# A change to a kernel

A Trainium2 kernel in raw Bass. Each change is traced through the code before it is run; then its result is given, and at the end why.

## The inputs

From the reference program:

~~~python
kernel_name = 'mk_gnn_resnorm_d2_gnn_r16_2f83c0'
~~~

The reference program's inputs, by name, type and shape:

~~~text
x: float32 [2500, 128]
src: int32 [82500]
dst: int32 [82500]
edge_attr_100: float32 [82500, 100]
edge_weight: float32 [82500]
L0_gnn_mlp_w1: float32 [6, 100, 128]
L0_gnn_mlp_b1: float32 [6, 128]
L0_gnn_mlp_w2: float32 [6, 128, 128]
L0_gnn_mlp_b2: float32 [6, 128]
L0_gnn_conv_w1: float32 [6, 128, 128]
L0_gnn_conv_w2: float32 [6, 128, 128]
L0_gnn_conv_b2: float32 [6, 128]
L0_gnn_lin_w: float32 [6, 128, 128]
L0_gnn_lin_b: float32 [6, 128]
L1_gnn_W1: float32 [3, 128, 128]
L1_gnn_b1: float32 [3, 128]
L1_gnn_W2: float32 [3, 128, 128]
L1_gnn_b2: float32 [3, 128]
L1_gnn_eps: float32 [3]
~~~

## The kernel

This version passes the check below. Parts that the changes do not touch are left out, as marked.

~~~python
import concourse.bass as bass
from concourse import mybir
from contextlib import ExitStack
import math
P = 128
N = 2500
E = 82500
F = 128
G = 100
L0 = 6
L1 = 3
TPG = 4
GE = TPG * P
S = 6
U = 18
Q = U // S
NG = -(-E // GE)
NIT = NG // U
assert NG % U == 0 and U % S == 0
EP = NG * GE
WIN = 32
KMAX = N // WIN + 1
CH = 512
NCH = -(-N // CH)
NP = NCH * CH
START_MAX = N
NCOL = N + WIN
NB = NP // P
# ... lines 29 to 34 stand in the diff
CUTOFF = 10.0
LN2 = math.log(2.0)
XCLAMP = 40.0
LN_EPS = 1e-5
EW_W1, EW_W2, EW_B1, EW_N = 0, F, 2 * F, 2 * F + 1
# ... lines 40 to 50 stand in the diff
        def psum(name, n):
            return [ctx.enter_context(nc.psum_tensor(f"{name}{i}", [P, 512], f32)) for i in range(n)]
        def sem(name):
            return ctx.enter_context(nc.semaphore(name))
        def slot_sems(name, n=S):
            return [sem(f"{name}{i}") for i in range(n)]
        hT = sb("hT", [P, NP])
        aggT = sb("aggT", [P, NP])
        ident = sb("ident", [P, P])
# ... lines 60 to 68 stand in the diff
        b2_rest = sb("b2_rest", [1, 2, F])
        b2_flat = sb("b2_flat", [1, 3, F], bf16)
        b2_parts = sb("b2_parts", [3, GE], bf16)
        node_w = sb("node_w", [P, NW_N])
        cb2_ln2 = sb("cb2_ln2", [P, 1])
# ... lines 74 to 77 left out
        base_f = sb("base_f", [P, NG])
        base_i = sb("base_i", [P, NG], i32)
        span_max = sb("span_max", [P, 1])
# ... lines 81 to 83 left out
        counts = sb("counts", [P, NB + 1, NCOL], bf16)
        src_f = sb("src_f", [P, NG * TPG])
        scratch = counts[:, :, :].rearrange("p b n -> p (b n)").bitcast(f32)
# ... lines 87 to 92 stand in the diff
        ones_mat = sb("ones_mat", [P, P], bf16)
        rel_count = sb("rel_count", [P, BT])
# ... lines 95 to 98 left out
        attr = attr_buf[0:G]
        xT = attr_buf[:, 0:NCH, :].rearrange("p c n -> p (c n)")
        idx = sb("idx", [P, S, TPG], i32)
        rows = sb("rows", [P, S, GE])
        stage = rows[:, 0:NCH, :]
        rel_now = sb("rel_now", [P, U * TPG])
        cut_now = sb("cut_now", [P, U * TPG])
        win_now = sb("win_now", [P, WIN])
# ... lines 107 to 112 stand in the diff
        onehot = sb("onehot", [P, 2, HB * TPG, WIN])
        msg_flat = msg[:, :, :].rearrange("p b n -> p (b n)").bitcast(bf16)
        hi, mid, lo = parts = [src_hot[:, 0, :], src_hot[:, 1, :], msg_flat[:, 0:NP]]
        ps_h, ps_w, ps_a = (psum(name, 2) for name in ("ps_h", "ps_w", "ps_a"))
# ... lines 117 to 130 stand in the diff
                                                            ("mm2_", "msg_", "hot_", "agg_", "add_"))
        equal_done = slot_sems("equal_")
        exp_done = slot_sems("exp_")
        slices_set, win_set, count_slices = sem("slices_set"), sem("win_set"), sem("count_slices")
        tile_hot, tile_counted = slot_sems("tile_hot", TPG), slot_sems("tile_counted", TPG)
        count_added = sem("count_added")
        counts_ready = sem("counts_ready")
        hi_done, mid_done, lo_done, agg_sum, agg_in = (sem(s) for s in
            ("hi_done", "mid_done", "lo_done", "agg_sum", "agg_in"))
# ... lines 140 to 152 stand in the diff
        class Uses:
            def __init__(self, eng, n):
                self.eng, self.n, self.regs = eng, n, {}
# ... lines 156 to 160 left out
            def wait(self, sems, u):
                self.eng.wait_ge(sems[u % S], self.value(u))
            def wait_count(self, sem, j):
                self.eng.wait_ge(sem, self.value(j * S))
            def wait_dma(self, sems, u, dmas=1):
                self.eng.wait_ge(sems[u % S], self.value(u, 16 * dmas, 0))
        def reached(c):
# ... lines 168 to 173 stand in the diff
        block = ctx.enter_context(nc.Block())
        @block.sync
        def _(sp):
# ... lines 177 to 184 stand in the diff
                    with sp.Fori(0, NIT) as it:
                        uses = Uses(sp, layer * (K * NIT) + k * NIT + it)
                        for u in range(U):
                            g = it * U + u
                            uses.wait(msg_done, u - S)
                            sp.dma_start(idx[:, u % S, :], src_d[bass.ds(g, 1)].rearrange("a p t -> (a p) t")
                                         ).then_inc(idx_in[u % S], 16)
                            if with_attr:
                                uses.wait(mm1_done, u - S)
# ... lines 194 to 215 stand in the diff
                sp.wait_ge(gin_w_free, g + 1)
                sp.dma_start(gin_w[:, :], gin_w_d[bass.ds(g, 1)].rearrange("a p t -> (a p) t")
                             ).then_inc(gin_w_in, 16)
                with sp.If(most > COUNT_MAX):
                    edge_loads(L0 + g, False)
# ... lines 221 to 239 stand in the diff
                        for u in range(U):
                            uses.wait_dma(idx_in, u)
                            uses.wait(msg_done, u - S)
# ... lines 243 to 257 stand in the diff
                pe.sem_inc(s, 1)
            def project(c, m, copied):
                pe.wait_ge(proj_copied, copied)
                for j in range(CH // P):
                    mm = pe.matmul(ps_t[c % 2][:, j * P:(j + 1) * P], hT[:, c * CH + j * P:c * CH + (j + 1) * P],
                                   m, start=True, stop=True)
                mm.then_inc(proj_done, 1)
# ... lines 265 to 269 left out
            K = load_passes(pe)
            def aggregate(uses, u, source):
                uses.wait(hot_done, u - u % HB)
                uses.wait(add_done, u - 2)
                for t in range(TPG):
                    mm = pe.matmul(ps_a[u % 2][:, 0:WIN], source[:, t * F:(t + 1) * F], onehot[:, u // HB % 2, u % HB * TPG + t, :],
                                   start=(t == 0), stop=(t == TPG - 1))
                mm.then_inc(agg_done[u % S], 1)
            def count_tile(uses, q):
# ... lines 279 to 282 left out
                for b in range(NB + 1):
                    src_side = src_hot[:, q % 2, b * P:(b + 1) * P] if b < NB else ones_mat[:, :]
                    mm = pe.matmul(ps_c[:, b * WIN:(b + 1) * WIN], src_side, dst_hot[:, j % 2, t, :],
# ... lines 286 to 295 stand in the diff
                                pe.wait_ge(b2_in, layer * (16 * TPG) + 16 * TPG)
                            if i < U:
                                uses.wait_dma(attr_in, i)
                                uses.wait(ssp_done, i - 2)
# ... lines 300 to 302 left out
                            if 0 <= u < U:
# ... lines 304 to 306 left out
                                for t in range(TPG):
                                    mm = pe.matmul(ps_w[u % 2][:, t * F:(t + 1) * F], hid[:, u % 3, t * P:(t + 1) * P],
                                                   edge_w[:, EW_W2:EW_W2 + F], start=False, stop=(t == TPG - 1))
                                mm.then_inc(mm2_done[u % S], 1)
                            u = i - 4
                            if u >= 0:
                                uses.wait(msg_done, u)
# ... lines 314 to 338 stand in the diff
                        pe.wait_ge(ln_sum, r * NCH + c + 1)
                        if c >= 2:
# ... lines 341 to 353 left out
            with pe.Fori(0, L1) as g:
# ... lines 355 to 365 left out
                with pe.Else():
                    for c in range(NCH):
                        for r, done in enumerate((hi_done, mid_done, lo_done)):
                            for b in range(NB):
# ... lines 370 to 376 left out
                                mm = pe.matmul(ps_t[c % 2][:, 0:reached(c)], parts[r][:, b * P:(b + 1) * P],
# ... lines 378 to 395 left out
            for c in range(NCH):
                pe.wait_ge(ln_done, NCH + c + 1)
                project(c, ident[:, :], (L0 + L1 + 1) * NCH + c + 1)
# ... lines 399 to 442 stand in the diff
                        act.wait_ge(ln_dev, r * NCH + c + 1)
                        if c >= 2:
                            act.wait_ge(ln_var, r * NCH + c - 1)
                        act.activation(lg[:, c % 2, :], col(hT, c), ACT.Square).then_inc(ln_sq, 1)
# ... lines 447 to 454 left out
            most = load_most_edges(act)
# ... lines 456 to 462 stand in the diff
                        if c < NCH:
                            act.wait_ge(proj_done, (g + (L0 + 1)) * NCH + c + 1)
                            act.copy(col(hi, c), ps_t[c % 2]).then_inc(hi_done, 1)
# ... lines 466 to 472 stand in the diff
                                 ).then_inc(agg_in, 1)
                act.wait_ge(gin_w_in, g * 16 + 16)
                for c in range(NCH):
                    act.wait_ge(n_prod1, (g + L0) * NCH + c + 1)
                    if c >= 2:
                        act.wait_ge(n_prod2, (g + L0) * NCH + c - 1)
                    act.activation(hid[:, c % 2, :], ps_h[c % 2][:, :], ACT.Relu,
                                   bias=gin_w[:, GW_B1:GW_B1 + 1]).then_inc(n_act, 1)
            layer_norm(1)
            for c in range(NCH):
                done = (L0 + L1 + 1) * NCH + c
# ... lines 484 to 493 left out
            act.wait_ge(out_done, 16 * (NCH + (1 if N % P else 0)))
        @block.vector
# ... lines 496 to 503 stand in the diff
            dve.wait_ge(pre, 1)
            grouped = dst_f[:, :].rearrange("p (g t) -> p g t", t=TPG)
            dve.tensor_reduce(base_f[:, :], grouped, AX.X, ALU.min)
# ... lines 507 to 512 stand in the diff
            dve.tensor_copy(src_f[:, :], src_i).then_inc(pre, 1)
            dve.wait_ge(ends_reduced, 1)
            dve.tensor_scalar(base_f[:, :], ends_all[:, 0, :], -1.0, None, ALU.mult).then_inc(pre, 1)
            dve.tensor_tensor(span, ends_all[:, 0, :], ends_all[:, 1, :], ALU.add).then_inc(pre, 1)
# ... lines 517 to 520 left out
            dve.wait_ge(pre, 10)
            dve.tensor_scalar(span_s[:, :], span_i[:, :], WIN.bit_length() - 1, None, ALU.arith_shift_right
                              ).then_inc(pre, 1)
            dve.wait_ge(pre, 11)
# ... lines 525 to 542 stand in the diff
                        t[:, first:first + tiles].unsqueeze(2).broadcast_to([P, tiles, WIN]))
            def match(u, signal):
                win, dst = windows_of(rel_now, u * TPG, HB * TPG)
                dve.tensor_tensor(onehot[:, u // HB % 2, :, :], win, dst, ALU.is_equal).then_inc(signal[u % S], 1)
# ... lines 547 to 566 left out
            def count_hot(uses, q):
                before = q - 2
                uses.wait_count(tile_counted[before % TPG], before // TPG)
                if q % TPG == 0:
                    win, dst = windows_of(rel_count, q, TPG)
# ... lines 572 to 574 left out
            def add_counts(uses, j, b):
# ... lines 576 to 579 left out
                dve.tensor_tensor(window, window, ps_c.rearrange("p (b w) -> p b w", w=WIN), ALU.add
                                  ).then_inc(count_added, 1)
            def iteration_slices(it, n):
# ... lines 583 to 589 stand in the diff
                    rest = b2_row[:, :] if r == 0 else b2_rest[:, r - 1, :]
                    dve.tensor_copy(b2_flat[:, r, :], rest).then_inc(b2_split, 1)
                    if r < 2:
# ... lines 593 to 601 stand in the diff
                        dve.wait_ge(win_set, (layer * K + k) * 2 + 2)
                        uses = Uses(dve, n)
# ... lines 604 to 609 stand in the diff
                                dve.tensor_scalar(xc[:, i % 2, :], ps_h[i % 2][:, :], edge_w[:, EW_B1:EW_B1 + 1],
                                                  XCLAMP, ALU.add, ALU.min).then_inc(clamp_done[i % S], 1)
# ... lines 612 to 629 left out
                            if i in COUNT_STEP:
# ... lines 631 to 659 stand in the diff
                for c in range(NCH + 2):
# ... lines 661 to 664 left out
                    if c >= 2:
# ... lines 666 to 670 left out
                        if keep:
                            dve.wait_ge(ln_done, r * NCH + d + 1)
                            dve.tensor_copy(col(xT, d), col(hT, d)).then_inc(ln_keep, 1)
# ... lines 674 to 683 stand in the diff
            most = load_most_edges(dve)
            with dve.Fori(0, L1) as g:
                dve.wait_ge(gin_w_in, g * 16 + 16)
                dve.tensor_scalar(eps1[:, :], gin_w[:, GW_EPS:GW_EPS + 1], 1.0, None, ALU.add).then_inc(eps1_set, 1)
# ... lines 688 to 694 stand in the diff
                            dve.wait_ge(win_set, ((g + L0) * K + k) * 2 + 2)
                            uses = Uses(dve, n)
                            iteration_slices(it, n)
# ... lines 698 to 713 left out
                for c in range(NCH + 2):
# ... lines 715 to 721 left out
                    if c >= 2:
                        d = c - 2
                        dve.wait_ge(n_prod2, (g + L0) * NCH + d + 1)
                        dve.tensor_scalar(col(hT, d), ps_w[d % 2][:, :], gin_w[:, GW_B2:GW_B2 + 1], None, ALU.add
# ... lines 726 to 732 stand in the diff
           L1_gnn_W1, L1_gnn_b1, L1_gnn_W2, L1_gnn_b2, L1_gnn_eps):
    import numpy as np
# ... lines 735 to 742 left out
    xT = np.ascontiguousarray(padded(arr(x), NP).T)
    src_g = np.ascontiguousarray(padded(arr(src), EP).reshape(NG, TPG, P).transpose(0, 2, 1))
    src_c = by_column(padded(arr(src), EP))
# ... lines 746 to 759 stand in the diff
    ident = np.eye(P, dtype=np.float32)
# ... lines 761 to 767 stand in the diff
        args.append(nc.dram_tensor(f"in_{name}", a.shape, mybir.dt.from_np(a.dtype), kind="ExternalInput").ap())
    out = nc.dram_tensor("out", (N, F), mybir.dt.float32, kind="ExternalOutput").ap()
    gnn_program(nc, *args, out)
    return run_bass_kernel_spmd(nc, [arrays], core_ids=[0]).results[0]["out"]
~~~

## The check

Each version is built for the chip and then run in the instruction-level simulator with its race detector on. The run must end, and the outputs must be finite and agree with the reference within bounds. A version can fail by a data race, a semaphore race, a deadlock, NaN or inf, wrong values, a read of memory that it has not written, or a refusal by the build. The simulator fills memory that was never written with NaN and refuses most reads of bytes that still belong to an earlier tile.

## Change 1, to the kernel above

~~~diff
--- before.py
+++ after.py
@@ -29,6 +29,8 @@
 HB = 2
 BG = NG // (L0 * NIT)
 BT = BG * TPG
+EARLY_AT = [(c + 1) * CH * NIT // N + 1 for c in range(NCH - 1)]
+assert len(set(EARLY_AT)) == NCH - 1 and EARLY_AT[-1] < NIT
 assert S % HB == 0 and U % HB == 0
 assert BG * L0 * NIT == NG and BG == Q
 COUNT_MAX = 255
@@ -40,11 +42,11 @@
 NW_CW2, NW_LIN, NW_NEXT, NW_CB2, NW_LB, NW_N = 0, F, 2 * F, 3 * F, 3 * F + 1, 3 * F + 2
 GW_W1, GW_W2, GW_B1, GW_B2, GW_EPS, GW_N = 0, F, 2 * F, 2 * F + 1, 2 * F + 2, 2 * F + 3
 COUNT_STEP = {1 + q + 2 * (q // TPG): q for q in range(BT)}
-def gnn_program(nc, xT_d, src_d, srcc_d, dst_d, ew_d, attr_d, edge_w_d, b2_d, first_w_d, node_w_d, gin_w_d, ident_d, iota_d, out_d):
+def gnn_program(nc, xT_d, src_d, srcc_d, dst_d, plan_d, ew_d, attr_d, edge_w_d, b2_d, first_w_d, node_w_d, gin_w_d, ident_d, iota_d, out_d):
     f32, i32, bf16, i16 = mybir.dt.float32, mybir.dt.int32, mybir.dt.bfloat16, mybir.dt.int16
     ACT, ALU, AX = mybir.ActivationFunctionType, mybir.AluOpType, mybir.AxisListType
     RMAX = bass.bass_isa.ReduceOp.max
-    table_d = nc.dram_tensor("node_table", [NP, F], f32, kind="Internal").ap()
+    table_d = [nc.dram_tensor(f"node_table{i}", [NP, F], f32, kind="Internal").ap() for i in range(2)]
     with ExitStack() as ctx:
         def sb(name, shape, dt=f32):
             return ctx.enter_context(nc.sbuf_tensor(name, shape, dt))
@@ -60,9 +62,13 @@
         mean_mat = sb("mean_mat", [P, P])
         ones3 = sb("ones3", [3, P], bf16)
         iota = sb("iota", [P, NP], i16)
-        half = sb("half", [P, 1])
+        half_col = sb("half_col", [P, 1])
         half_pi = sb("half_pi", [P, 1])
         eps_col = sb("eps_col", [P, 1])
+        plan = sb("plan", [P, NG + NIT])
+        early_now = sb("early_now", [P, NIT], i32)
+        slack = sb("slack", [P, 1])
+        sorted_dst = sb("sorted_dst", [P, 1])
         edge_w = sb("edge_w", [P, EW_N])
         b1_ln2 = sb("b1_ln2", [P, 1])
         b2_row = sb("b2_row", [1, F])
@@ -87,6 +93,10 @@
         dst_i, src_i, len_raw, len_mask = (scratch[:, i * NG * TPG:(i + 1) * NG * TPG] for i in range(4))
         dst_i, src_i = dst_i.bitcast(i32), src_i.bitcast(i32)
         ends, ends_all, span = (scratch[:, (4 * TPG + 2 * i) * NG:(4 * TPG + min(2 * i + 2, 5)) * NG] for i in range(3))
+        TABLES, ALL = (4 * TPG + 5) * NG, (NB + 1) * NCOL // 2
+        CLEAR_ACT = TABLES + 2 * NP
+        CLEAR_DVE = CLEAR_ACT + 5000
+        CLEAR_POOL = CLEAR_DVE + 4800
         ends, ends_all = (t.rearrange("p (a g) -> p a g", a=2) for t in (ends, ends_all))
         src_hot = sb("src_hot", [P, 2, NP], bf16)
         dst_hot = sb("dst_hot", [P, 2, TPG, WIN], bf16)
@@ -107,6 +117,7 @@
         xc = sb("xc", [P, 2, GE])
         first_w = xc[:, 1, 0:F]
         ex = sb("ex", [P, 2, GE])
+        stage_one = ex[:, 0, :]
         lg = sb("lg", [P, 2, GE])
         hid = sb("hid", [P, 3, GE])
         msg = sb("msg", [P, 3, GE])
@@ -117,14 +128,17 @@
         ps_pair = ctx.enter_context(nc.psum_tensor("ps_pair", [P, 1024], f32))
         ps_t = [ps_pair[:, 0:512], ps_pair[:, 512:1024]]
         ps_c = ps_pair[:, 0:(NB + 1) * WIN]
-        dst_in, first_in, consts_in, consts_set = sem("dst_in"), sem("first_in"), sem("consts_in"), sem("consts_set")
+        dst_in, first_in, plan_in, consts_in, consts_set = (sem(s) for s in
+            ("dst_in", "first_in", "plan_in", "consts_in", "consts_set"))
         pre = sem("pre")
         ends_reduced, cosine_done, ready = sem("ends_reduced"), sem("cosine_done"), sem("ready")
         edge_w_in, node_w_in, gin_w_in = sem("edge_w_in"), sem("node_w_in"), sem("gin_w_in")
         b2_split, b2_in = sem("b2_split"), sem("b2_in")
-        node_w_free, gin_w_free = sem("node_w_free"), sem("gin_w_free")
+        gin_w_free = sem("gin_w_free")
         b1_set, cb2_set, eps1_set = sem("b1_set"), sem("cb2_set"), sem("eps1_set")
-        table_in = slot_sems("table_in", NCH)
+        table_in = sem("table_in")
+        early_set, act_cleared, pool_cleared, dve_cleared = (sem(s) for s in
+            ("early_set", "act_cleared", "pool_cleared", "dve_cleared"))
         attr_in, idx_in, rows_in = slot_sems("attr_in"), slot_sems("idx_in"), slot_sems("rows_in")
         mm1_done, clamp_done, log_done, ssp_done = (slot_sems(s) for s in ("mm1_", "clamp_", "log_", "ssp_"))
         mm2_done, msg_done, hot_done, agg_done, add_done = (slot_sems(s) for s in
@@ -140,13 +154,13 @@
         proj_done, proj_copied = sem("proj_done"), sem("proj_copied")
         n_prod1, n_clamp, n_exp, n_act, n_ssp, n_prod2 = (sem(s) for s in
             ("n_prod1", "n_clamp", "n_exp", "n_act", "n_ssp", "n_prod2"))
-        x_in = sem("x_in")
+        x_in, h_kept = sem("x_in"), sem("h_kept")
         h_done, agg_clear, z_done = sem("h_done"), sem("agg_clear"), sem("z_done")
         ln_sum, ln_mean, ln_dev, ln_sq, ln_var, ln_std, ln_inv, ln_done, ln_keep = (sem(s) for s in
             ("ln_sum", "ln_mean", "ln_dev", "ln_sq", "ln_var", "ln_std", "ln_inv", "ln_done", "ln_keep"))
         out_done = sem("out_done")
         gate = sem("gate")
-        table_rows = table_d.rearrange("(c j p) f -> c p j f", j=CH // P, p=P)
+        table_rows = [t.rearrange("(c j p) f -> c p j f", j=CH // P, p=P) for t in table_d]
         def load_passes(eng):
             eng.wait_ge(ready, 1)
             return eng.value_load(passes[0:1, 0:1], min_val=1, max_val=KMAX)
@@ -168,6 +182,8 @@
             return min(CH, NCOL - c * CH)
         def col(t, c):
             return t[:, c * CH:(c + 1) * CH]
+        def load_early(eng, it, least=0):
+            return eng.value_load(early_now[0:1, bass.ds(it, 1)], min_val=least, max_val=NCH - 1)
         def load_most_edges(eng):
             eng.wait_ge(counts_ready, 1)
             return eng.value_load(most_edges_i[0:1, 0:1], min_val=0, max_val=COUNT_MAX + 1)
@@ -177,8 +193,19 @@
             sp.dma_start(dst_i, dst_d).then_inc(dst_in, 16)
             sp.dma_start(first_w, first_w_d).then_inc(first_in, 16)
             sp.dma_start(hT[:, :], xT_d).then_inc(first_in, 16)
+            sp.dma_start(plan[:, :], plan_d).then_inc(plan_in, 16)
             for t, s in ((len_raw, ew_d), (src_i, srcc_d), (ident, ident_d), (iota, iota_d)):
                 sp.dma_start(t[:, :], s).then_inc(consts_in, 16)
+            def edge_weights(layer):
+                sp.dma_start(edge_w[:, :], edge_w_d[bass.ds(layer, 1)].rearrange("a p t -> (a p) t")
+                             ).then_inc(edge_w_in, 16)
+                sp.dma_start(b2_row[:, :], b2_d[bass.ds(layer, 1)].rearrange("a p t -> (a p) t")
+                             ).then_inc(edge_w_in, 16)
+                sp.wait_ge(b2_split, layer * 5 + 5)
+                for t in range(TPG):
+                    sp.dma_start(b2_parts[:, t * F:(t + 1) * F], b2_flat[0:1, :, :]).then_inc(b2_in, 16)
+            sp.dma_start(node_w[:, :], node_w_d[0]).then_inc(node_w_in, 16)
+            edge_weights(0)
             K = load_passes(sp)
             def edge_loads(layer, with_attr):
                 with sp.Fori(0, K) as k:
@@ -194,22 +221,12 @@
                                 sp.dma_start(attr[:, u % S, :], attr_d[bass.ds(g, 1)].rearrange("a p t -> (a p) t")
                                              ).then_inc(attr_in[u % S], 16)
             with sp.Fori(0, L0) as layer:
-                sp.wait_ge(add_done[(U - 1) % S], layer * (K * (NIT * Q)) + 1)
-                sp.dma_start(edge_w[:, :], edge_w_d[bass.ds(layer, 1)].rearrange("a p t -> (a p) t")
-                             ).then_inc(edge_w_in, 16)
-                sp.dma_start(b2_row[:, :], b2_d[bass.ds(layer, 1)].rearrange("a p t -> (a p) t")
-                             ).then_inc(edge_w_in, 16)
-                sp.wait_ge(b2_split, layer * 5 + 5)
-                for t in range(TPG):
-                    sp.dma_start(b2_parts[:, t * F:(t + 1) * F], b2_flat[0:1, :, :]).then_inc(b2_in, 16)
-                sp.wait_ge(node_w_free, layer + 1)
-                sp.wait_ge(proj_done, layer * NCH + NCH)
-                sp.dma_start(node_w[:, :], node_w_d[bass.ds(layer, 1)].rearrange("a p t -> (a p) t")
-                             ).then_inc(node_w_in, 16)
                 edge_loads(layer, True)
+                sp.wait_ge(add_done[(U - 1) % S], (layer + 1) * (K * (NIT * Q)) + 1)
+                edge_weights(layer + 1)
             sp.wait_ge(add_done[(U - 1) % S], L0 * (K * (NIT * Q)) + 1)
             sp.dma_start(xT, xT_d).then_inc(x_in, 16)
-            sp.wait_ge(node_w_free, L0 + 1)
+            sp.wait_ge(node_w_in, 16 * (L0 + 1))
             sp.wait_ge(proj_done, (L0 + 1) * NCH)
             most = load_most_edges(sp)
             with sp.Fori(0, L1) as g:
@@ -221,19 +238,20 @@
         @block.gpsimd
         def _(pool):
             pool.memset(half_pi[:, :], math.pi / 2).then_inc(consts_set, 1)
-            pool.memset(half[:, :], 0.5).then_inc(consts_set, 1)
+            pool.memset(half_col[:, :], 0.5).then_inc(consts_set, 1)
             pool.memset(ones3[:, :], 1.0).then_inc(consts_set, 1)
             pool.memset(ones_mat[:, :], 1.0).then_inc(consts_set, 1)
             pool.memset(mean_mat[:, :], 1.0 / F).then_inc(consts_set, 1)
             pool.memset(eps_col[:, :], LN_EPS).then_inc(consts_set, 1)
+            pool.memset(scratch[:, CLEAR_DVE:CLEAR_POOL], 0.0).then_inc(pool_cleared, 1)
             pool.wait_ge(pre, 3)
             pool.partition_all_reduce(ends_all[:, :, :].rearrange("p a g -> p (a g)"),
                                       ends[:, :, :].rearrange("p a g -> p (a g)"), P, RMAX).then_inc(ends_reduced, 1)
+            pool.memset(scratch[:, CLEAR_POOL:ALL], 0.0).then_inc(pool_cleared, 1)
             K = load_passes(pool)
-            def gather(layer, tables):
-                for c in range(NCH):
-                    pool.wait_ge(table_in[c], tables * 16)
-                    pool.sem_inc(gate, 1)
+            def gather(layer, tables, half):
+                pool.wait_ge(table_in, tables * (16 * NCH))
+                pool.sem_inc(gate, 1)
                 with pool.Fori(0, K) as k:
                     with pool.Fori(0, NIT) as it:
                         uses = Uses(pool, layer * (K * NIT) + k * NIT + it)
@@ -243,15 +261,17 @@
                             pool.sem_inc(gate, 1)
                             for t in range(TPG):
                                 pool.indirect_dma_start(
-                                    out=rows[:, u % S, t * F:(t + 1) * F], out_offset=None, in_=table_d[:, :],
+                                    out=rows[:, u % S, t * F:(t + 1) * F], out_offset=None, in_=table_d[half][:, :],
                                     in_offset=bass.IndirectOffsetOnAxis(ap=idx[:, u % S, t:t + 1], axis=0),
                                 ).then_inc(rows_in[u % S], 16)
-            with pool.Fori(0, L0) as layer:
-                gather(layer, layer + 1)
+            with pool.Fori(0, L0 // 2) as pair:
+                for half in range(2):
+                    layer = pool.snap(pair * 2 + half)
+                    gather(layer, layer + 1, half)
             most = load_most_edges(pool)
             with pool.If(most > COUNT_MAX):
                 with pool.Fori(L0, L0 + L1) as layer:
-                    gather(layer, layer + 2)
+                    gather(layer, layer + 2, 0)
         @block.tensor
         def _(pe):
             for s in mm1_done + mm2_done + agg_done + tile_counted:
@@ -286,10 +306,29 @@
                                    start=(t == 0 and b % (512 // WIN) == 0), stop=(t == TPG - 1),
                                    skip_group_check=True)
                 mm.then_inc(tile_counted[t], 1)
+            def node_chunk(start, done):
+                pe.matmul(ps_h[0][:, :], node_w[:, NW_CW2:NW_CW2 + F], aggT[:, bass.ds(start, CH)],
+                          start=True, stop=True).then_inc(n_prod1, 1)
+                pe.wait_ge(n_ssp, done)
+                pe.matmul(ps_w[0][:, :], node_w[:, NW_LIN:NW_LIN + F], hid[:, 0, :], start=True, stop=True
+                          ).then_inc(n_prod2, 1)
+                pe.wait_ge(h_done, done)
+                pe.wait_ge(proj_copied, done + (NCH + 1))
+                for j in range(CH // P):
+                    mm = pe.matmul(ps_t[0][:, j * P:(j + 1) * P], hid[:, 1, j * P:(j + 1) * P],
+                                   node_w[:, NW_NEXT:NW_NEXT + F], start=True, stop=True)
+                mm.then_inc(proj_done, 1)
+            pe.wait_ge(early_set, 1)
             with pe.Fori(0, L0) as layer:
                 with pe.Fori(0, K) as k:
                     with pe.Fori(0, NIT) as it:
                         uses = Uses(pe, layer * (K * NIT) + k * NIT + it)
+                        with pe.If(load_early(pe, it) > 0):
+                            early = load_early(pe, it, 1)
+                            start = pe.snap(early * CH - CH)
+                            pe.wait_ge(node_w_in, layer * 16 + 16)
+                            uses.wait(add_done, -1)
+                            node_chunk(start, layer * NCH + early)
                         for i in range(U + 4):
                             if i == 0:
                                 pe.wait_ge(edge_w_in, layer * 32 + 32)
@@ -314,25 +353,30 @@
                                 aggregate(uses, u, msg[:, u % 3, :])
                             if i - 1 in COUNT_STEP:
                                 count_tile(uses, COUNT_STEP[i - 1])
-                pe.wait_ge(node_w_in, layer * 16 + 16)
-                pe.wait_ge(add_done[(U - 1) % S], (layer + 1) * (K * (NIT * Q)) + 1)
-                for c in range(NCH + 2):
-                    if c < NCH:
-                        if c >= 2:
-                            pe.wait_ge(n_ssp, layer * NCH + c - 1)
-                        pe.matmul(ps_h[c % 2][:, :], node_w[:, NW_CW2:NW_CW2 + F], col(aggT, c),
-                                  start=True, stop=True).then_inc(n_prod1, 1)
-                    d = c - 1
-                    if 0 <= d < NCH:
-                        pe.wait_ge(n_ssp, layer * NCH + d + 1)
-                        if d >= 2:
-                            pe.wait_ge(h_done, layer * NCH + d - 1)
-                        pe.matmul(ps_w[d % 2][:, :], node_w[:, NW_LIN:NW_LIN + F], hid[:, d % 2, :],
-                                  start=True, stop=True).then_inc(n_prod2, 1)
-                    d = c - 2
-                    if d >= 0:
-                        pe.wait_ge(h_done, layer * NCH + d + 1)
-                        project(d, node_w[:, NW_NEXT:NW_NEXT + F], layer * NCH + NCH + d + 1)
+                with pe.If(load_early(pe, NIT - 1) > 0):
+                    pe.wait_ge(node_w_in, layer * 16 + 16)
+                    pe.wait_ge(add_done[(U - 1) % S], (layer + 1) * (K * (NIT * Q)) + 1)
+                    node_chunk((NCH - 1) * CH, layer * NCH + NCH)
+                with pe.Else():
+                    pe.wait_ge(node_w_in, layer * 16 + 16)
+                    pe.wait_ge(add_done[(U - 1) % S], (layer + 1) * (K * (NIT * Q)) + 1)
+                    for c in range(NCH + 2):
+                        if c < NCH:
+                            if c >= 2:
+                                pe.wait_ge(n_ssp, layer * NCH + c - 1)
+                            pe.matmul(ps_h[c % 2][:, :], node_w[:, NW_CW2:NW_CW2 + F], col(aggT, c),
+                                      start=True, stop=True).then_inc(n_prod1, 1)
+                        d = c - 1
+                        if 0 <= d < NCH:
+                            pe.wait_ge(n_ssp, layer * NCH + d + 1)
+                            if d >= 2:
+                                pe.wait_ge(h_done, layer * NCH + d - 1)
+                            pe.matmul(ps_w[d % 2][:, :], node_w[:, NW_LIN:NW_LIN + F], hid[:, d % 2, :],
+                                      start=True, stop=True).then_inc(n_prod2, 1)
+                        d = c - 2
+                        if d >= 0:
+                            pe.wait_ge(h_done, layer * NCH + d + 1)
+                            project(d, node_w[:, NW_NEXT:NW_NEXT + F], layer * NCH + NCH + d + 1)
             def layer_norm(r):
                 for c in range(NCH + 1):
                     if c < NCH:
@@ -399,44 +443,77 @@
         @block.scalar
         def _(act):
             act.preload_act_table_set("natural_log_exp_and_others")
+            act.wait_ge(agg_clear, NCH)
+            act.copy(scratch[:, TABLES:TABLES + NP], aggT[:, :]).then_inc(act_cleared, 1)
+            act.copy(scratch[:, TABLES + NP:CLEAR_ACT], aggT[:, :]).then_inc(act_cleared, 1)
             act.sem_inc(proj_copied, 2)
             for s in exp_done + log_done:
                 act.sem_inc(s, 1)
-            def project(table, c):
+            def store(rows_of_chunk, c, half):
+                def to(table):
+                    act.dma_start(table_rows[table][bass.ds(c, 1)].rearrange("c p j f -> (c p) j f"),
+                                  rows_of_chunk.rearrange("p (j f) -> p j f", f=F)).then_inc(table_in, 16)
+                if isinstance(half, int):
+                    to(half)
+                else:
+                    with act.If(half > 0):
+                        to(1)
+                    with act.Else():
+                        to(0)
+            def project(table, c, half):
                 act.wait_ge(proj_done, table * NCH + c + 1)
                 act.copy(stage[:, c, :], ps_t[c % 2]).then_inc(proj_copied, 1)
                 act.wait_ge(proj_copied, table * NCH + c + 3)
-                act.dma_start(table_rows[c], stage[:, c, :].rearrange("p (j f) -> p j f", f=F)
-                              ).then_inc(table_in[c], 16)
+                store(stage[:, c, :], c, half)
             for c in range(NCH):
-                project(0, c)
+                project(0, c, 0)
             act.wait_ge(consts_set, 6)
             act.wait_ge(pre, 4)
             act.activation(cut[:, :], cut[:, :], ACT.Sin, bias=half_pi[:, :], scale=-math.pi / CUTOFF
                            ).then_inc(cosine_done, 1)
             act.preload_act_table_set("natural_log_exp_and_others")
             K = load_passes(act)
+            def node_chunk(c, done, half):
+                act.wait_ge(n_clamp, done)
+                act.activation(xc[:, 0, :], xc[:, 0, :], ACT.Exp).then_inc(n_exp, 1)
+                act.wait_ge(n_exp, done)
+                act.activation(lg[:, 0, :], xc[:, 0, :], ACT.Ln, bias=half_col[:, :], scale=0.5).then_inc(n_act, 1)
+                act.wait_ge(proj_done, done + NCH)
+                act.wait_ge(table_in, (done + (NCH - 1)) * 16)
+                act.copy(stage_one, ps_t[0]).then_inc(proj_copied, 1)
+                act.wait_ge(proj_copied, done + (NCH + 2))
+                store(stage_one, c, half)
+            act.wait_ge(early_set, 1)
             with act.Fori(0, L0) as layer:
+                next_half = act.snap((layer + 1) & 1)
                 with act.Fori(0, K) as k:
                     with act.Fori(0, NIT) as it:
                         uses = Uses(act, layer * (K * NIT) + k * NIT + it)
+                        with act.If(load_early(act, it) > 0):
+                            early = load_early(act, it, 1)
+                            node_chunk(act.snap(early - 1), layer * NCH + early, next_half)
                         for u in range(U):
                             uses.wait(clamp_done, u)
-                            act.activation(ex[:, u % 2, :], xc[:, u % 2, :], ACT.Exp).then_inc(exp_done[u % S], 1)
+                            act.activation(xc[:, u % 2, :], xc[:, u % 2, :], ACT.Exp).then_inc(exp_done[u % S], 1)
                             uses.wait(exp_done, u)
-                            act.activation(lg[:, u % 2, :], ex[:, u % 2, :], ACT.Ln, bias=half[:, :], scale=0.5
+                            act.activation(lg[:, u % 2, :], xc[:, u % 2, :], ACT.Ln, bias=half_col[:, :], scale=0.5
                                            ).then_inc(log_done[u % S], 1)
-                for c in range(NCH + 2):
-                    if c < NCH:
-                        act.wait_ge(n_clamp, layer * NCH + c + 1)
-                        act.activation(ex[:, c % 2, :], xc[:, c % 2, :], ACT.Exp).then_inc(n_exp, 1)
-                        act.wait_ge(n_exp, layer * NCH + c + 1)
-                        act.activation(lg[:, c % 2, :], ex[:, c % 2, :], ACT.Ln, bias=half[:, :], scale=0.5
-                                       ).then_inc(n_act, 1)
-                    if c >= 2:
-                        project(layer + 1, c - 2)
-            for c in range(NCH):
-                act.wait_ge(table_in[c], 16 * (L0 + 1))
+                with act.If(load_early(act, NIT - 1) > 0):
+                    node_chunk(NCH - 1, layer * NCH + NCH, next_half)
+                with act.Else():
+                    for c in range(NCH + 2):
+                        if c < NCH:
+                            act.wait_ge(n_clamp, layer * NCH + c + 1)
+                            act.activation(xc[:, c % 2, :], xc[:, c % 2, :], ACT.Exp).then_inc(n_exp, 1)
+                            act.wait_ge(n_exp, layer * NCH + c + 1)
+                            act.activation(lg[:, c % 2, :], xc[:, c % 2, :], ACT.Ln, bias=half_col[:, :], scale=0.5
+                                           ).then_inc(n_act, 1)
+                        if c >= 2:
+                            project(layer + 1, c - 2, next_half)
+                act.wait_ge(proj_done, layer * NCH + 2 * NCH)
+                act.dma_start(node_w[:, :], node_w_d[bass.ds(layer + 1, 1)].rearrange("a p t -> (a p) t")
+                              ).then_inc(node_w_in, 16)
+            act.wait_ge(table_in, (L0 + 1) * NCH * 16)
             def layer_norm(r):
                 for c in range(NCH + 1):
                     if c < NCH:
@@ -456,7 +533,7 @@
             with act.Fori(0, L1) as g:
                 with act.If(most > COUNT_MAX):
                     for c in range(NCH):
-                        project(g + (L0 + 1), c)
+                        project(g + (L0 + 1), c, 0)
                     act.sem_inc(agg_in, NCH)
                 with act.Else():
                     for c in range(NCH + 1):
@@ -466,7 +543,7 @@
                         if c >= 1:
                             act.wait_ge(proj_copied, (g + (L0 + 1)) * NCH + c + 2)
                             act.copy(col(mid, c - 1), stage[:, c - 1, :]).then_inc(mid_done, 1)
-                    act.wait_ge(agg_clear, g + (L0 + 1))
+                    act.wait_ge(agg_clear, (g + (L0 + 1)) * NCH)
                     for c in range(NCH):
                         act.wait_ge(agg_sum, g * NCH + c + 1)
                         act.copy(aggT[:, c * CH:c * CH + reached(c)], ps_t[c % 2][:, 0:reached(c)]
@@ -496,8 +573,9 @@
         def _(dve):
             for s in clamp_done + ssp_done + msg_done + equal_done + hot_done + add_done + tile_hot + [count_added]:
                 dve.sem_inc(s, 1)
-            dve.sem_inc(node_w_free, 1)
             dve.sem_inc(gin_w_free, 1)
+            dve.sem_inc(h_kept, 1)
+            dve.memset(aggT[:, :], 0.0).then_inc(agg_clear, NCH)
             dve.wait_ge(dst_in, 16)
             dst_f = rel
             dve.tensor_copy(dst_f[:, :], dst_i).then_inc(pre, 1)
@@ -507,6 +585,7 @@
             dve.tensor_reduce(ends[:, 1, :], grouped, AX.X, ALU.max).then_inc(pre, 1)
             dve.wait_ge(pre, 2)
             dve.tensor_scalar(ends[:, 0, :], base_f[:, :], -1.0, None, ALU.mult).then_inc(pre, 1)
+            dve.memset(scratch[:, CLEAR_ACT:CLEAR_DVE], 0.0).then_inc(dve_cleared, 1)
             dve.wait_ge(consts_in, 16 * 4)
             dve.tensor_scalar(cut[:, :], len_raw, 0.0, CUTOFF, ALU.max, ALU.min).then_inc(pre, 1)
             dve.tensor_scalar(len_mask, len_raw, 0.0, None, ALU.is_ge).then_inc(pre, 1)
@@ -525,18 +604,30 @@
             dve.tensor_scalar(passes[:, :], span_s[:, :], 1.0, None, ALU.add).then_inc(pre, 1)
             dve.wait_ge(pre, 12)
             dve.sem_inc(ready, 1)
+            dve.wait_ge(plan_in, 16)
+            dve.tensor_tensor(plan[:, 0:NG], base_f[:, :], plan[:, 0:NG], ALU.subtract).then_inc(pre, 1)
+            dve.tensor_scalar(sorted_dst[:, :], span_max[:, :], float(WIN), None, ALU.is_lt).then_inc(pre, 1)
+            dve.wait_ge(pre, 14)
+            dve.tensor_reduce(slack[:, :], plan[:, 0:NG], AX.X, ALU.min).then_inc(pre, 1)
+            dve.wait_ge(pre, 15)
+            dve.scalar_tensor_tensor(out=sorted_dst[:, :], in0=slack[:, :], scalar=0.0, in1=sorted_dst[:, :],
+                                     op0=ALU.is_ge, op1=ALU.mult).then_inc(pre, 1)
+            dve.wait_ge(pre, 16)
+            dve.tensor_scalar(early_now[:, :], plan[:, NG:NG + NIT], sorted_dst[:, :], None, ALU.mult
+                              ).then_inc(early_set, 1)
             dve.tensor_tensor(grouped, grouped, base_f[:, :].unsqueeze(2).broadcast_to([P, NG, TPG]),
                               ALU.subtract).then_inc(pre, 1)
             dve.scalar_tensor_tensor(out=len_raw, in0=len_raw, scalar=CUTOFF, in1=len_mask,
                                      op0=ALU.is_le, op1=ALU.mult).then_inc(pre, 1)
             dve.wait_ge(cosine_done, 1)
             dve.tensor_scalar(cut[:, :], cut[:, :], 1.0, 0.5, ALU.add, ALU.mult).then_inc(pre, 1)
-            dve.wait_ge(pre, 15)
+            dve.wait_ge(pre, 19)
             dve.tensor_tensor(cut[:, :], cut[:, :], len_raw, ALU.mult).then_inc(pre, 1)
-            dve.memset(aggT[:, :], 0.0).then_inc(agg_clear, 1)
-            dve.wait_ge(pre, 16)
-            dve.memset(scratch, 0.0).then_inc(pre, 1)
-            dve.wait_ge(pre, 17)
+            dve.wait_ge(pre, 20)
+            dve.memset(scratch[:, 0:TABLES], 0.0).then_inc(dve_cleared, 1)
+            dve.wait_ge(act_cleared, 2)
+            dve.wait_ge(pool_cleared, 2)
+            dve.wait_ge(dve_cleared, 2)
             K = load_passes(dve)
             def windows_of(t, first, tiles):
                 return (win_now[:, :].unsqueeze(1).broadcast_to([P, tiles, WIN]),
@@ -583,7 +674,7 @@
                 dve.tensor_copy(rel_now[:, :], rel[:, bass.ds(it * (U * TPG), U * TPG)]).then_inc(slices_set, 1)
                 dve.tensor_copy(cut_now[:, :], cut[:, bass.ds(it * (U * TPG), U * TPG)]).then_inc(slices_set, 1)
                 dve.wait_ge(slices_set, n * 2 + 2)
-            with dve.Fori(0, L0) as layer:
+            def prepare_edge_weights(layer):
                 dve.wait_ge(edge_w_in, layer * 32 + 32)
                 dve.tensor_scalar(b1_ln2[:, :], edge_w[:, EW_B1:EW_B1 + 1], -LN2, None, ALU.add).then_inc(b1_set, 1)
                 for r in range(3):
@@ -593,9 +684,30 @@
                         dve.wait_ge(b2_split, layer * 5 + 2 * r + 1)
                         dve.tensor_tensor(b2_rest[:, r, :], rest, b2_flat[:, r, :], ALU.subtract).then_inc(b2_split, 1)
                         dve.wait_ge(b2_split, layer * 5 + 2 * r + 2)
+            def node_chunk(start, done, next_layer=None):
+                dve.wait_ge(n_prod1, done)
+                dve.tensor_scalar(xc[:, 0, :], ps_h[0][:, :], node_w[:, NW_CB2:NW_CB2 + 1], XCLAMP, ALU.add, ALU.min
+                                  ).then_inc(n_clamp, 1)
+                dve.memset(aggT[:, bass.ds(start, CH)], 0.0).then_inc(agg_clear, 1)
+                dve.wait_ge(n_act, done)
+                dve.scalar_tensor_tensor(out=hid[:, 0, :], in0=ps_h[0][:, :], scalar=cb2_ln2[:, :],
+                                         in1=lg[:, 0, :], op0=ALU.add, op1=ALU.max).then_inc(n_ssp, 1)
+                dve.wait_ge(n_prod2, done)
+                dve.wait_ge(h_kept, done)
+                columns = hT[:, bass.ds(start, CH)]
+                dve.scalar_tensor_tensor(out=hid[:, 1, :], in0=ps_w[0][:, :], scalar=node_w[:, NW_LB:NW_LB + 1],
+                                         in1=columns, op0=ALU.add, op1=ALU.add).then_inc(h_done, 1)
+                dve.wait_ge(h_done, done)
+                dve.tensor_copy(columns, hid[:, 1, :]).then_inc(h_kept, 1)
+            prepare_edge_weights(0)
+            with dve.Fori(0, L0) as layer:
+                dve.wait_ge(node_w_in, layer * 16 + 16)
+                dve.tensor_scalar(cb2_ln2[:, :], node_w[:, NW_CB2:NW_CB2 + 1], -LN2, None, ALU.add
+                                  ).then_inc(cb2_set, 1)
                 with dve.Fori(0, K) as k:
                     dve.wait_ge(b1_set, layer + 1)
-                    dve.wait_ge(agg_clear, layer + 1)
+                    dve.wait_ge(cb2_set, layer + 1)
+                    dve.wait_ge(agg_clear, layer * NCH + NCH)
                     window_starts(k, layer * K + k)
                     with dve.Fori(0, NIT) as it:
                         n = dve.snap(layer * (K * NIT) + k * NIT + it)
@@ -604,6 +716,9 @@
                         iteration_slices(it, n)
                         counted = dve.snap(layer * NIT + it)
                         count_slices_now(counted, n)
+                        with dve.If(load_early(dve, it) > 0):
+                            early = load_early(dve, it, 1)
+                            node_chunk(dve.snap(early * CH - CH), layer * NCH + early)
                         for i in range(U + 5):
                             if i < U:
                                 uses.wait(mm1_done, i)
@@ -631,29 +746,28 @@
                                 count_hot(uses, COUNT_STEP[i])
                             if i - 2 in COUNT_STEP and COUNT_STEP[i - 2] % TPG == TPG - 1:
                                 add_counts(uses, COUNT_STEP[i - 2] // TPG, counted)
-                dve.wait_ge(node_w_in, layer * 16 + 16)
-                dve.tensor_scalar(cb2_ln2[:, :], node_w[:, NW_CB2:NW_CB2 + 1], -LN2, None, ALU.add
-                                  ).then_inc(cb2_set, 1)
-                dve.wait_ge(cb2_set, layer + 1)
-                for c in range(NCH + 2):
-                    if c < NCH:
-                        dve.wait_ge(n_prod1, layer * NCH + c + 1)
-                        dve.tensor_scalar(xc[:, c % 2, :], ps_h[c % 2][:, :], node_w[:, NW_CB2:NW_CB2 + 1],
-                                          XCLAMP, ALU.add, ALU.min).then_inc(n_clamp, 1)
-                    if 1 <= c <= NCH:
-                        d = c - 1
-                        dve.wait_ge(n_act, layer * NCH + d + 1)
-                        dve.scalar_tensor_tensor(out=hid[:, d % 2, :], in0=ps_h[d % 2][:, :], scalar=cb2_ln2[:, :],
-                                                 in1=lg[:, d % 2, :], op0=ALU.add, op1=ALU.max).then_inc(n_ssp, 1)
-                    if c >= 2:
-                        d = c - 2
-                        dve.wait_ge(n_prod2, layer * NCH + d + 1)
-                        dve.scalar_tensor_tensor(out=col(hT, d), in0=ps_w[d % 2][:, :],
-                                                 scalar=node_w[:, NW_LB:NW_LB + 1], in1=col(hT, d),
-                                                 op0=ALU.add, op1=ALU.add).then_inc(h_done, 1)
-                dve.wait_ge(h_done, layer * NCH + NCH)
-                dve.sem_inc(node_w_free, 1)
-                dve.memset(aggT[:, :], 0.0).then_inc(agg_clear, 1)
+                with dve.If(load_early(dve, NIT - 1) > 0):
+                    node_chunk((NCH - 1) * CH, layer * NCH + NCH)
+                with dve.Else():
+                    for c in range(NCH + 2):
+                        if c < NCH:
+                            dve.wait_ge(n_prod1, layer * NCH + c + 1)
+                            dve.tensor_scalar(xc[:, c % 2, :], ps_h[c % 2][:, :], node_w[:, NW_CB2:NW_CB2 + 1],
+                                              XCLAMP, ALU.add, ALU.min).then_inc(n_clamp, 1)
+                        if 1 <= c <= NCH:
+                            d = c - 1
+                            dve.wait_ge(n_act, layer * NCH + d + 1)
+                            dve.scalar_tensor_tensor(out=hid[:, d % 2, :], in0=ps_h[d % 2][:, :], scalar=cb2_ln2[:, :],
+                                                     in1=lg[:, d % 2, :], op0=ALU.add, op1=ALU.max).then_inc(n_ssp, 1)
+                        if c >= 2:
+                            d = c - 2
+                            dve.wait_ge(n_prod2, layer * NCH + d + 1)
+                            dve.scalar_tensor_tensor(out=col(hT, d), in0=ps_w[d % 2][:, :],
+                                                     scalar=node_w[:, NW_LB:NW_LB + 1], in1=col(hT, d),
+                                                     op0=ALU.add, op1=ALU.add).then_inc(h_done, 1)
+                    dve.memset(aggT[:, :], 0.0).then_inc(agg_clear, NCH)
+                    dve.sem_inc(h_kept, NCH)
+                prepare_edge_weights(layer + 1)
             def layer_norm(r, keep):
                 for c in range(NCH):
                     dve.tensor_tensor(col(hT, c), col(hT, c), col(xT, c), ALU.add).then_inc(ln_sum, 1)
@@ -674,10 +788,11 @@
             uses = Uses(dve, L0 * (K * NIT))
             uses.wait_count(count_added, -1)
             dve.tensor_reduce(most_edges[:, :], counts[:, NB, 0:N], AX.X, ALU.max).then_inc(pre, 1)
-            dve.wait_ge(pre, 18)
+            dve.wait_ge(pre, 21)
             dve.tensor_scalar(most_edges_i[:, :], most_edges[:, :], float(COUNT_MAX + 1), None, ALU.min
                               ).then_inc(counts_ready, 1)
             dve.wait_ge(x_in, 16)
+            dve.wait_ge(h_kept, L0 * NCH + 1)
             dve.wait_ge(proj_done, (L0 + 1) * NCH)
             layer_norm(0, True)
             dve.wait_ge(ln_keep, NCH)
@@ -688,7 +803,7 @@
                 with dve.If(most > COUNT_MAX):
                     with dve.Fori(0, K) as k:
                         dve.wait_ge(eps1_set, g + 1)
-                        dve.wait_ge(agg_clear, g + (L0 + 1))
+                        dve.wait_ge(agg_clear, (g + (L0 + 1)) * NCH)
                         window_starts(k, (g + L0) * K + k)
                         with dve.Fori(0, NIT) as it:
                             n = dve.snap((g + L0) * (K * NIT) + k * NIT + it)
@@ -726,7 +841,7 @@
                                           ).then_inc(h_done, 1)
                 dve.wait_ge(h_done, (g + L0 + 1) * NCH)
                 dve.sem_inc(gin_w_free, 1)
-                dve.memset(aggT[:, :], 0.0).then_inc(agg_clear, 1)
+                dve.memset(aggT[:, :], 0.0).then_inc(agg_clear, NCH)
             layer_norm(1, False)
 def kernel(x, src, dst, edge_attr_100, edge_weight, L0_gnn_mlp_w1, L0_gnn_mlp_b1, L0_gnn_mlp_w2, L0_gnn_mlp_b2,
            L0_gnn_conv_w1, L0_gnn_conv_w2, L0_gnn_conv_b2, L0_gnn_lin_w, L0_gnn_lin_b,
@@ -746,14 +861,21 @@
     dst_c = by_column(padded(arr(dst), EP, N))
     ew_c = by_column(padded(arr(edge_weight), EP))
     attr = np.ascontiguousarray(padded(arr(edge_attr_100), EP).reshape(NG, GE, G).transpose(0, 2, 1))
+    plan = np.zeros((P, NG + NIT), np.float32)
+    for c, it in enumerate(EARLY_AT):
+        plan[:, it * U:NG] = (c + 1) * CH
+        plan[:, NG + it] = c + 1
     w1 = np.zeros((L0, P, F), np.float32)
     w1[:, :G] = arr(L0_gnn_mlp_w1)
     edge_w = np.concatenate([w1, arr(L0_gnn_mlp_w2), arr(L0_gnn_mlp_b1)[:, :, None]], axis=2)
     first_w = np.ascontiguousarray(arr(L0_gnn_conv_w1)[0])
     next_w = np.roll(arr(L0_gnn_conv_w1), -1, axis=0)
+    edge_w = np.concatenate([edge_w, edge_w[:1]])
     b2_row = np.ascontiguousarray(arr(L0_gnn_mlp_b2)[:, None, :])
+    b2_row = np.concatenate([b2_row, b2_row[:1]])
     node_w = np.concatenate([arr(L0_gnn_conv_w2), arr(L0_gnn_lin_w), next_w, arr(L0_gnn_conv_b2)[:, :, None],
                              arr(L0_gnn_lin_b)[:, :, None]], axis=2)
+    node_w = np.concatenate([node_w, node_w[:1]])
     eps = np.ascontiguousarray(np.broadcast_to(arr(L1_gnn_eps)[:, None, None], (L1, P, 1)))
     gin_w = np.concatenate([arr(L1_gnn_W1), arr(L1_gnn_W2), arr(L1_gnn_b1)[:, :, None],
                             arr(L1_gnn_b2)[:, :, None], eps], axis=2)
@@ -761,7 +883,7 @@
     iota = np.ascontiguousarray(np.broadcast_to(np.arange(NP, dtype=np.int16), (P, NP)))
     nc = bacc.Bacc("TRN2", target_bir_lowering=False, num_devices=1)
     arrays, args = {}, []
-    for name, a in (("xT", xT), ("src", src_g), ("src_by_column", src_c), ("dst", dst_c), ("edge_len", ew_c), ("attr", attr),
+    for name, a in (("xT", xT), ("src", src_g), ("src_by_column", src_c), ("dst", dst_c), ("plan", plan), ("edge_len", ew_c), ("attr", attr),
                     ("edge_w", edge_w), ("b2_row", b2_row), ("first_w", first_w), ("node_w", node_w), ("gin_w", gin_w),
                     ("ident", ident), ("iota", iota)):
         arrays[f"in_{name}"] = a
~~~

### Trace

1. Hunks in order.
- Constants: `EARLY_AT` is added.
- Signature and tables: `plan_d`; `table_d` becomes two DRAM tables.
- SBUF: `half_col`, `plan`, `early_now`, `slack`, `sorted_dst`; `CLEAR_*` cuts of `scratch`; `stage_one` on `ex[:, 0, :]`.
- Semaphores: one `table_in`; `plan_in`, `early_set`, three `*_cleared`, `h_kept`; `node_w_free` removed.
- SP: `edge_weights(0)` up front, `edge_weights(layer + 1)` after each layer's loads.
- Pool: two memsets of `scratch`; gather by `half`.
- PE, ACT, DVE: `node_chunk` under an `If` on `early_now`, old node phase under `Else`; Exp in place in `xc`; `node_w` reload moved to ACT; `prepare_edge_weights` split out; `agg_clear` counts in NCH.
- Host: `plan` built, weights padded by one layer.

2. Constants. NG = 162, NIT = 9, Q = 3, NCH = 5, NP = 2560. `EARLY_AT`: 4608//2500+1 = 2, then 4, 6, 8. All are distinct and 8 < 9, so the asserts hold. `early_now[8]` is 4 when sorted, so the post-loop test takes the chunk-5 branch exactly when chunks 1 to 4 ran early.

3. Does `scratch` stay fully cleared? TABLES = 21·162 = 3402 and ALL = 21·2532/2 = 26586. DVE clears 0..3402 and 8522..13522, ACT 3402..8522, Pool 13522..18322 and 18322..26586. There is no gap or overlap. The tables live below 3402, and their last reader is behind `dve.wait_ge(pre, 20)`. ACT's source `aggT` is zeroed first, behind `agg_clear` NCH. DVE waits all three semaphores before counting.

4. `pre` counts. The printed total is 12 at `passes`. New: plan 13, `sorted_dst` 14, `slack` 15, product 16; then grouped 17, `len_raw` 18, cut 19, product 20, `most_edges` 21. The waits 14, 15, 16, 19, 20 and 21 match. `plan` is DMA-written behind `plan_in`. PE and ACT wait `early_set`. DVE's own first `load_early` comes after later DVE completions (`pre` 20, `dve_cleared` 2), and the Trainium skill describes the DVE queue as strict FIFO.

5. Is chunk c final when taken early? `plan` demands base >= (c+1)·512 for every group from it·U, and `span_max < WIN` gives K = 1. At it = 2 the groups from 36 on add at column 512 or above. Earlier groups are done by `uses.wait(add_done, -1)`. DVE clears only the chunk after `n_prod1`, so a window that crosses into the next chunk survives.

6. PSUM. `node_chunk` uses `ps_h[0]`, `ps_w[0]` and `ps_t[0]`, and `ps_t[0]` shares a bank with `ps_c`. The last `add_counts` of an iteration runs at i = 18 on DVE, ahead of `h_done` in the next, which PE awaits before writing `ps_t[0]`. Can the first `count_tile` at i = 2 hit ACT's copy of `ps_t[0]`? At i = 2 PE waits `ssp_done(0)`, which needs `log_done(0)`, issued on ACT behind that copy. The chain orders them.

7. In-place Exp: clamp(i) overwrites `xc[i%2]` with only `mm1_done(i)` printed before it. mm1(i) waits `ssp_done(i-2)`, which follows log(i-2), so Ln has finished reading. In the chunk, `n_act` precedes the next clamp. `hid[:, 1]` is next written at u = 1, behind log(1), behind ACT's wait on `proj_done`.

8. Chunk counts, layer 0. `proj_copied` starts at 2+5 = 7; PE with done = 1 waits 7; ACT after its copy waits 8. For done = 5 PE waits 11, reached after four early copies. `table_in`: done = 1 waits 80, done = 5 waits 144 (nine stores), so `stage_one` has at most one store in flight and no partial count can stand in. `h_kept` starts at 1, so wait 1 passes and each later chunk waits for the previous copy. Final wait is 31 = 1+30; the `Else` adds NCH by `sem_inc`, where `proj_done` supplies the completion. `agg_clear` gives 5 per layer plus the first 5; GIN waits 35 at g = 0.

9. Table halves. Layer 0 gathers table 0 and stores to 1; layer 5 stores to 0. GIN uses 0, with `tables` 8 after seven layers of stores. A store in layer L overwrites what layer L-1 gathered, whose adds are all behind.

10. Weights. ACT reloads `node_w` after `proj_done` reaches layer·5+10, past every PE and DVE reader. `node_w_in` totals 7·16, which SP awaits. SP blocks in `b2_split` 5 before its `load_passes`, but every DMA that DVE needs to get there is already issued. At layer end SP waits for DVE's prepare, which comes after the node phase and needs nothing later from SP. The padded index 6 exists in all three arrays.

11. Register question. `uses.wait(add_done, -1)` is the first use of `uses` on PE and sits inside `pe.If`. If `value` caches in `self.regs`, later waits on the same value (such as `ssp_done` at i = 0 and 1, `add_done` for u = 0) could take a register set only in a taken branch. The body of `value` is left out. What would a weak wait cost? The previous iteration ends on `msg_done(17)`, which follows ssp(17), so the `ssp_done` waits are redundant. aggregate(0) comes after `msg_done(0)`, which DVE issues after the previous adds. A stale lower value is harmless; a garbage high value would hang. This stays open as a risk.

12. Build questions. `"c p j f -> (c p) j f"` merges a size-1 axis whose stride does not fit; only the builder decides. `then_inc(agg_clear, NCH)` puts 5 on a compute instruction, where the Trainium skill says compute semaphores step by 1; the code's `sem_inc(proj_copied, 2)` already adds more than 1. New SBUF is about 0.8 KiB per partition; the total cannot be formed with declarations left out.

13. Weighing. No printed access is unordered and every count closes. The riskiest new access is ACT's copy of `ps_t[0]` beside `ps_c`, closed by `uses.wait(ssp_done, i - 2)` at i = 2. Remaining doubts are the register cached inside the PE `If` and a refusal by the builder. The forecast is a pass.

Verdict before the run: it passes the check (chance of passing: 68 in 100).

### Result

The version failed with a semaphore race.

~~~text
SemaphoreRace: The program ends on core 0 but no engine of the core is ordered after these semaphore increments. Wait for each on core 0 before the program ends (a plain Pool drain also waits for Pool's own DMAs):
  semaphore $113 b2_in: SP (I-391) (incremented it to 400), SP (I-392) (incremented it to 416), SP (I-393) (incremented it to 432), SP (I-394) (incremented it to 448)
~~~

## Trying a fix

The message says that nothing is ordered after the four DMA increments that take `b2_in` from 384 to 448. `edge_weights` issues TPG = 4 DMAs into `b2_parts`, each adding 16, so one call adds 64. The change calls it once up front and then as `edge_weights(layer + 1)` in all L0 = 6 layers: seven calls, 448. PE waits for `layer * (16 * TPG) + 16 * TPG`, at most 384 at layer 5. The seventh, padded load has no reader. Its `edge_w_in` increments are awaited by `prepare_edge_weights(layer + 1)`, and SP awaits the padded `node_w_in`, but `b2_in` has no such wait. The repair can supply a wait for 448 after the loop. SP beside its `node_w_in` wait suits: it issues these DMAs, and the uniform loop stays.

~~~diff
--- before.py
+++ after.py
@@ -228,4 +228,5 @@
             sp.dma_start(xT, xT_d).then_inc(x_in, 16)
             sp.wait_ge(node_w_in, 16 * (L0 + 1))
+            sp.wait_ge(b2_in, (L0 + 1) * (16 * TPG))
             sp.wait_ge(proj_done, (L0 + 1) * NCH)
             most = load_most_edges(sp)
~~~

The new wait is for 7 * 64 = 448, exactly the last value in the message, so SP is ordered after all four DMAs. They are already issued and depend on no later SP work, so the wait cannot deadlock. No memory is added. The message names no other semaphore, and the padded `edge_w_in` and `node_w_in` loads are awaited. What remains is a fault reported only after this check, such as wrong values; a pass is likely. Chance of passing: 86 in 100.

The patched version passed the check.

The pass confirms that one wait at the final total was enough under this check; the patched version was not run on a chip. It cures the missing order and gives up nothing of the change, though the useless load stays. "The seventh, padded load has no reader" is too wide: `prepare_edge_weights(6)` reads its `edge_w` and `b2_row`, and only `b2_parts` goes unread. ACT could wait instead, beside its `table_in` wait.

## Why change 1 failed

Before the change there were six loads, and PE's wait in the last layer covered the last of them. In the printed code no later PE trip reads these `b2_parts`, so results would not change; whether a DMA still unfinished at the program's end harms a chip is not settled here.

The trace in hindsight. Step 10 went wrong. It noted "`node_w_in` totals 7·16, which SP awaits" and "The padded index 6 exists in all three arrays", and followed `b2_split` through the added load, but did not ask who waits for the load's own `b2_in`. Step 13 then stated "every count closes" with that count unmade. The method was in hand: the final total was checked for one semaphore of the padded loads, and the same sum for `b2_in` needs printed lines alone.

The register doubt of step 11 and the builder doubts of step 12 did not come true: the patched version keeps `uses.wait(add_done, -1)` inside the PE `If`, the `(c p)` merge and `then_inc(agg_clear, NCH)`, and it passed.

To carry over. When a change prefetches one trip ahead and pads the arrays for the extra load, take each semaphore that load increments and compare its final total with the largest value any engine waits for; this checker requires every DMA increment to be ordered before the program ends, even when the data is never used.
